# A change to a kernel

A Trainium2 kernel in raw Bass. Each change is traced through the code before it is run; then its result is given, and at the end why.

## The inputs

From the reference program:

~~~python
kernel_name = 'mk_vit_tower_d1_tok_img1024_r4_e381e9'
~~~

The reference program's inputs, by name, type and shape:

~~~text
x: float32 [64, 3, 96, 96]
L0_tok_W: float32 [256, 768]
L0_tok_b: float32 [256]
L0_tok_cls_token: float32 [1, 1, 256]
L0_tok_pos_embedding: float32 [1, 37, 256]
L0_attn_Wq: float32 [256, 1024]
L0_attn_bq: float32 [1024]
L0_attn_Wk: float32 [256, 1024]
L0_attn_bk: float32 [1024]
L0_attn_Wv: float32 [256, 1024]
L0_attn_bv: float32 [1024]
L0_attn_Wo: float32 [1024, 256]
L0_attn_bo: float32 [256]
L0_ffn_q_node_w: float32 [15, 256]
L0_ffn_q_node_b: float32 [15]
L0_ffn_q_w1: float32 [16, 256, 64]
L0_ffn_q_b1: float32 [16, 64]
L0_ffn_q_w2: float32 [16, 64, 256]
L0_ffn_q_b2: float32 [16, 256]
L0_ffn_k_node_w: float32 [15, 256]
L0_ffn_k_node_b: float32 [15]
L0_ffn_k_w1: float32 [16, 256, 64]
L0_ffn_k_b1: float32 [16, 64]
L0_ffn_k_w2: float32 [16, 64, 256]
L0_ffn_k_b2: float32 [16, 256]
L0_ffn_v_node_w: float32 [15, 256]
L0_ffn_v_node_b: float32 [15]
L0_ffn_v_w1: float32 [16, 256, 64]
L0_ffn_v_b1: float32 [16, 64]
L0_ffn_v_w2: float32 [16, 64, 256]
L0_ffn_v_b2: float32 [16, 256]
~~~

## The kernel

This version passes the check below. Parts that the changes do not touch are left out, as marked.

~~~python
import concourse.bass as bass
from concourse import mybir
from contextlib import ExitStack
import numpy as np
IMAGES, CHANNELS, SIDE, PATCH, D = 64, 3, 96, 16, 256
PATCHES = (SIDE // PATCH) ** 2
PER_TILE = 3
ROWS = PER_TILE * (PATCHES + 1) + 1
TILES = -(-IMAGES // PER_TILE)
GT = 4
GROUPS = -(-TILES // GT)
TAIL = TILES - GT * (GROUPS - 1)
W = GT * ROWS
KX = CHANNELS * PATCH * PATCH // 128
KD = D // 128
HEADS, HD = 16, 64
PAIRS = HEADS // 2
# ... lines 18 to 27 left out
WT = 2 * GT * KX * ROWS
WQ = WT + 2 * KX * D
WSIZE = 2 * KD * INNER
WK, WV, WO = WQ + WSIZE, WQ + 2 * WSIZE, WQ + 3 * WSIZE
ARENA = WO + WSIZE
W1 = [0, WQ, WV]
W2 = [WSIZE, WK, WO]
STAGE = 1024
NODE_W = -1
PIECES, _at = [], 0
_HALVES = [(w, WSIZE // 2, half * STAGE, STAGE) for half in range(2) for w in (WV, WQ, WK, WO)]
_TREES = [(w, WSIZE // 2, half * STAGE, STAGE) for t in range(TREES) for w in (W1[t], W2[t]) for half in range(2)]
for _dst, _size, _off, _n in [(WT, KX * D, 0, STAGE), (WT, KX * D, STAGE, KX * D - STAGE), *_HALVES,
                              (NODE_W, KD * 128, 0, KD * 128), *_TREES]:
    PIECES.append((_at, _n, _dst, _size, _off))
    _at += _n
WT_PIECES = 2
HALF_PIECES = 4
P1_PIECES = WT_PIECES + 2 * HALF_PIECES + 1
SLOTS = 4
EARLY = P1_PIECES + 4
CONSTS = 4
# ... lines 50 to 55 stand in the diff
    R = ROWS
    HW = GT * R // 2
    with ExitStack() as ctx:
        def sb(name, shape, dt=f32):
            return ctx.enter_context(nc.sbuf_tensor("sb_" + name, shape, dt))
        def sem(name):
            return ctx.enter_context(nc.semaphore(name))
        arena = sb("arena", [128, ARENA], f32r)
        node_w = sb("node_w", [128, 2, KD, 128], f32r)
        xT = sb("xT", [128, 2, KD, W], f32r)
        pairT = sb("pairT", [128, 3, 2, W], f32r)
        e_sb = sb("e_sb", [128, TREES, HID], bf16)
        b2_sb = sb("b2_sb", [128, TREES, D], f32r)
        routeT = sb("routeT", [128, W], bf16)
        selT = sb("selT", [128, W], f32r)
        bitsT = sb("bitsT", [128, W], bf16)
        steer_sb = sb("steer_sb", [128, 256], bf16)
        x_raw = sb("x_raw", [128, GT, KX * R])
        x_flat = x_raw[:, :, :].rearrange("p t n -> p (t n)")
        h_all = sb("h_all", [128, TILES, D])
        xn = sb("xn", [R, GT, D])
        q_pad = sb("q_pad", [128, 2, 2, GT, 2, R], f32r)
        k_high = sb("k_high", [128, 2, W], f32r)
        v_sb = sb("v_sb", [128, 2, GT, D])
        s_sb = sb("s_sb", [128, 2, GT, 2 * R])
        bv_sb = sb("bv_sb", [R, INNER])
        bo_sb = sb("bo_sb", [R, D])
        pos_sb = sb("pos_sb", [R, D])
        mask_sb = sb("mask_sb", [R, R])
        maskb_sb = sb("maskb_sb", [R, R])
        id_sb = sb("id_sb", [128, 128])
# ... lines 87 to 93 stand in the diff
        var2 = sb("var2", [R, TILES])
        std2 = sb("std2", [R, TILES])
        rstd2 = sb("rstd2", [R, TILES])
        neg_max = sb("neg_max", [R, GT])
        row_sum = sb("row_sum", [R, GT])
        row_inv = sb("row_inv", [R, GT])
        h_stage = h_all[:, 3 * GT:5 * GT, :].rearrange("p t n -> p (t n)")
        k_low = pairT[:, 2, :, :]
        first_stage = h_all[:, GT:5 * GT, :].rearrange("p t n -> p (t n)")
        v_stage = v_sb[:, :, :, :].rearrange("p a t n -> p a (t n)")
        s_stage = s_sb[:, :, :, :].rearrange("p a t n -> p (a t n)")
        qT = x_flat[:, 0:2 * KD * W].rearrange("p (z k w) -> p z k w", z=2, k=KD)
        soft_in = s_sb[0:R, 0, 0:2, :].rearrange("p a b -> p (a b)")
        probs = s_sb[0:R, 0, 2:4, :].rearrange("p a b -> p (a b)")
        probsT = s_sb[0:R, 1, 0:2, :].rearrange("p a b -> p (a b)")
        v2 = v_sb[0:R, 0, :, :]
        out_sb = v_sb[0:R, 1, :, :]
        banks = [ctx.enter_context(nc.psum_tensor(f"bank{i}", [128, 512], f32)) for i in range(8)]
        ring = banks[0:2]
        wo_acc = banks[2:4]
        s_ps = banks[4:6]
# ... lines 115 to 126 left out
        staged = [sem(f"staged{i}") for i in range(SLOTS)]
# ... lines 128 to 132 left out
        x_lo = sem("x_lo")
        tok_done = sem("tok_done")
        h_ready = sem("h_ready")
        stat_step = sem("stat_step")
# ... lines 137 to 145 left out
        v_ready = sem("v_ready")
        q_done = sem("q_done")
# ... lines 148 to 150 left out
        k_done = sem("k_done")
        k_ready = sem("k_ready")
# ... lines 153 to 158 left out
        h2_ready = sem("h2_ready")
# ... lines 160 to 181 left out
        def part(base, size, low):
            return arena[:, base + low * size:base + (low + 1) * size]
        def tok_w(k, low):
            return part(WT, KX * D, low)[:, k * D:(k + 1) * D]
        def in_w(base, k, c, n, low):
            at = c // 512 * STAGE + k * 512 + c % 512
            return part(base, KD * INNER, low)[:, at:at + n]
        def out_w(base, c, m, n, low):
            return part(base, CH * D, low)[:, c * D + m:c * D + m + n]
# ... lines 191 to 195 left out
        def slot(i):
            n = PIECES[i][1]
            if i < P1_PIECES:
                at, arrived, turn = i % SLOTS, staged, i // SLOTS + 1
                dst = first_stage[:, at * STAGE:at * STAGE + n]
            elif i < EARLY:
                at, arrived, turn = (i - P1_PIECES) % 2, staged2, (i - P1_PIECES) // 2 + 1
                dst = x_flat[:, at * STAGE:at * STAGE + n]
            else:
                at, arrived, turn = (i - EARLY) % 2, staged3, (i - EARLY) // 2 + 1
                dst = (v_stage[:, 1, 0:n], s_stage[:, 0:n])[at]
            return dst, arrived[at], 16 * turn
        PRODUCTS = [(0, 0), (0, 1), (1, 0)]
        def tiles_of(g, lo, n):
            return bass.ds(g * GT + lo, n)
        def embed_bank(nt, tp):
            return ring[tp if nt == GT else 1]
# ... lines 213 to 220 stand in the diff
            return (i,) if first_group(g) and j <= 5 else ()
        def for_groups(eng, body):
            body(0, GT, GT)
            with eng.Fori(1, GROUPS - 2) as g:
                body(g, GT, GT)
            body(GROUPS - 2, GT, TAIL)
            body(GROUPS - 1, TAIL, 0)
        block = ctx.enter_context(nc.Block())
        @block.sync
        def _(sp):
            def load_x(g, half):
                sp.dma_start(x_raw[:, 2 * half:2 * half + 2, :],
                             x[tiles_of(g, 2 * half, 2), :, :].rearrange("t p n -> p t n")).then_inc(x_loaded[half], 16)
            def load_piece(i):
                at, n, _, _, _ = PIECES[i]
                dst, arrived, _ = slot(i)
                if SLOTS <= i < P1_PIECES:
                    sp.wait_ge(piece_lo, i + 1 - SLOTS)
                if P1_PIECES + 2 <= i < EARLY or i >= EARLY + 2:
                    sp.wait_ge(piece_lo, i - 1)
                sp.dma_start(dst, weights[:, at:at + n]).then_inc(arrived, 16)
            load_piece(0)
            load_x(0, 0)
            load_piece(1)
            load_x(0, 1)
            for i in range(WT_PIECES, SLOTS):
                load_piece(i)
# ... lines 248 to 258 stand in the diff
            sp.wait_ge(x_lo, 2 * (GROUPS - 1))
            load_x(GROUPS - 1, 0)
            sp.wait_ge(x_lo, 2 * (GROUPS - 1) + 1)
            for i in range(P1_PIECES, EARLY):
                load_piece(i)
            sp.wait_ge(o_done, PAIRS * (2 * (GROUPS - 1) + TAIL // 2))
            for i in range(EARLY, len(PIECES)):
                load_piece(i)
            def store(g, nt):
                sp.wait_ge(out_ready, 2 * g + nt // 2)
                sp.dma_start(out[tiles_of(g, 0, nt), :, :].rearrange("t p n -> p t n"),
                             out_sb[:, 0:nt, :]).then_inc(stored, 16)
            with sp.Fori(0, GROUPS - 1) as g:
                store(g, GT)
            store(GROUPS - 1, TAIL)
            sp.wait_ge(stored, 16 * GROUPS)
        @block.gpsimd
        def _(pool):
            nc.gpsimd.memset(q_pad[:, :, :, :, :, :].bitcast(f32), 0.0).then_inc(prelude, 1)
            def split_biases():
                b1_raw = h_stage[0:TREES, 0:HID]
                b2_raw = h_stage[:, STAGE:STAGE + TREES * D]
# ... lines 281 to 305 left out
            def add_bo(g, nt):
                pool.wait_ge(xn_ready, g + 1)
                h = h_all[0:R, tiles_of(g, 0, nt), :]
                nc.gpsimd.tensor_tensor(h, h, bo_sb[:, :].unsqueeze(1).to_broadcast([R, nt, D]), ALU.add).then_inc(bo_added, 1)
            def x_split_lo(g, half):
                pool.wait_ge(x_hi, 2 * g + half + 1)
                n = 2 * KX * R
                nc.gpsimd.tensor_tensor(arena[:, XLO + half * n:XLO + (half + 1) * n],
                                        x_raw[:, 2 * half:2 * half + 2, :].rearrange("p t n -> p (t n)"),
                                        arena[:, XHI + half * n:XHI + (half + 1) * n].bitcast(f32),
                                        ALU.subtract).then_inc(x_lo, 1)
# ... lines 317 to 321 left out
            with pool.Fori(2, GROUPS - 1) as g:
# ... lines 323 to 337 left out
            def normalise(g, nt):
                pool.wait_ge(rstd2_ready, g + 1)
                pool.wait_ge(t_done, KD * (GROUPS + g))
                cut = tiles_of(g, 0, nt)
                nc.gpsimd.tensor_tensor(xn[:, 0:nt, :], h_all[0:R, cut, :], mean2[:, cut].unsqueeze(2).to_broadcast([R, nt, D]),
                                        ALU.subtract).then_inc(centred, 1)
                pool.wait_ge(centred, g + 1)
                nc.gpsimd.tensor_tensor(xn[:, 0:nt, :], xn[:, 0:nt, :], rstd2[:, cut].unsqueeze(2).to_broadcast([R, nt, D]),
# ... lines 346 to 349 left out
            pool.wait_ge(tok_done, 2 * (GROUPS - 1) + TAIL // 2)
# ... lines 351 to 354 left out
            with pool.Fori(1, GROUPS - 1) as g:
# ... lines 356 to 358 left out
        def _(act):
# ... lines 360 to 363 left out
            def x_split_hi(g, half):
                act.wait_ge(x_loaded[half], 16 * (g + 1))
                if not first_group(g):
                    act.wait_ge(tok_done, 2 * g)
# ... lines 368 to 371 left out
            def root(g, nt):
                act.wait_ge(var_ready, g + 1)
                nc.scalar.activation(std[:, 0:nt], mv[:, 0:nt, 1], ACT.Sqrt).then_inc(std_ready, 1)
            def transposed_hi(n, nt):
                for k in range(KD):
                    act.wait_ge(t_done, KD * n + k + 1)
                    nc.scalar.activation(xT[:, 0, k, 0:nt * R], ring[k][:, 0:nt * R], ACT.Copy).then_inc(xT_hi, 1)
            def q_evac_hi(g, nt, j):
                act.wait_ge(q_done, PAIRS * g + j + 1)
# ... lines 381 to 388 left out
            def k_evac_hi(g, nt, j):
                act.wait_ge(k_done, PAIRS * g + j + 1)
# ... lines 391 to 397 left out
                    for half in range(2):
                        rows = slice(HD * half, HD * (half + 1))
                        src = o_ps[tp][rows, 0:2 * HW].rearrange("p (t h r) -> p t h r", t=2, h=2)
                        last = nc.scalar.activation(
                            pairT[rows, j % 2, 0, tp * HW:(tp + 1) * HW].rearrange("p (t r) -> p t r", r=R),
                            src[:, :, half, :], ACT.Copy)
                    last.then_inc(o_hi, 1)
            for i in (0, 1):
                split_hi(i)
                x_split_hi(0, i)
            for i in range(2, 6):
                split_hi(i)
            root(0, GT)
            transposed_hi(0, GT)
# ... lines 412 to 418 stand in the diff
                    for i in late_pieces(g, j):
# ... lines 420 to 436 stand in the diff
                nc.scalar.activation(std2[:, tiles_of(g, 0, nt)], var2[:, tiles_of(g, 0, nt)], ACT.Sqrt).then_inc(std2_ready, 1)
            for_groups(act, attention)
            root2(GROUPS - 1, TAIL)
            def hidden_hi(g, nt, s):
                act.wait_ge(up_done, 3 * CH * g + s + 1)
                if s >= 3:
                    act.wait_ge(down_done, 3 * CH * g + s - 2)
                nc.scalar.activation(pairT[:, s % 3, 0, 0:nt * R], hid_ps[s % 3][:, 0:nt * R], ACT.Relu).then_inc(hid_hi, 1)
            def probs_out(g, nt):
                act.wait_ge(pt_done, g + 1)
                nc.scalar.activation(probsT[:, 0:nt * R], ring[1][0:R, 0:nt * R], ACT.Copy).then_inc(pt_ready, 1)
            def ffn(g, nt, nxt, first=False):
                for s in range(TREES * CH + 2):
                    if s < TREES * CH:
                        hidden_hi(g, nt, s)
                    if first and s % 2 == 0 and EARLY + s // 2 < len(PIECES):
                        if s == 0:
                            act.wait_ge(piece_lo, EARLY)
                            act.wait_ge(q_done, PAIRS * GROUPS)
                            act.wait_ge(k_done, PAIRS * GROUPS)
# ... lines 457 to 477 left out
            with act.Fori(1, GROUPS - 2) as g:
                ffn(g, GT, GT)
            ffn(GROUPS - 2, GT, TAIL)
            ffn(GROUPS - 1, TAIL, 0)
            exps(GROUPS - 1, TAIL)
            probs_out(GROUPS - 1, TAIL)
        @block.vector
        def _(dve):
            def split_lo(i):
                src, _, _ = slot(i)
                dve.wait_ge(piece_hi, i + 1)
                nc.vector.tensor_tensor(piece_dst(i, 1), src, piece_dst(i, 0).bitcast(f32),
                                        ALU.subtract).then_inc(piece_lo, 1)
            def x_split_lo(g, half):
                dve.wait_ge(x_hi, 2 * g + half + 1)
                n = 2 * KX * R
                nc.vector.tensor_tensor(arena[:, XLO + half * n:XLO + (half + 1) * n],
# ... lines 495 to 524 stand in the diff
                    last = nc.vector.tensor_scalar(xn[:, t, :], h_all[0:R, tiles_of(g, t, 1), :].rearrange("p t n -> p (t n)"),
                                                   mv[:, t, 0:1], rstd[:, t:t + 1], ALU.subtract, ALU.mult)
                last.then_inc(xn_ready, 1)
            def transposed_lo(n, nt):
                for k in range(KD):
                    dve.wait_ge(xT_hi, KD * n + k + 1)
                    nc.vector.tensor_tensor(xT[:, 1, k, 0:nt * R], ring[k][:, 0:nt * R],
                                            xT[:, 0, k, 0:nt * R].bitcast(f32), ALU.subtract).then_inc(xT_lo, 1)
            def v_evac(g, nt, quarter, tp):
                if quarter >= 2:
                    dve.wait_ge(o_done, 2 * PAIRS * g + nt // 2 * (2 * quarter - 2))
                dve.wait_ge(v_done, PAIRS * g + nt // 2 * quarter + tp + 1)
                nc.vector.tensor_tensor(v_sb[0:R, quarter % 2, 2 * tp:2 * tp + 2, :],
                                        v_bank(nt, quarter, tp)[0:R, :].rearrange("p (t n) -> p t n", t=2),
                                        bv_sb[:, quarter * D:(quarter + 1) * D].unsqueeze(1).to_broadcast([R, 2, D]),
                                        ALU.add).then_inc(v_ready, 1)
            def q_evac_lo(g, nt, j):
                dve.wait_ge(q_hi, PAIRS * g + j + 1)
                for half in range(2):
                    rows = slice(HD * half, HD * (half + 1))
                    last = nc.vector.scalar_tensor_tensor(q_pad[rows, 1, j % 2, 0:nt, half, :],
# ... lines 546 to 548 left out
                                                          ALU.add, ALU.subtract)
                last.then_inc(q_ready, 1)
            def k_evac_lo(g, nt, j):
                dve.wait_ge(k_hi, PAIRS * g + j + 1)
                nc.vector.scalar_tensor_tensor(k_low[:, j % 2, 0:nt * R], qk_banks(nt, j)[1][:, 0:nt * R],
                                               cols_sb[:, PAIRS + j:PAIRS + j + 1], k_high[:, j % 2, 0:nt * R].bitcast(f32),
                                               ALU.add, ALU.subtract).then_inc(k_ready, 1)
            def s_evac(g, nt, j):
                if j >= 2:
                    dve.wait_ge(o_done, 2 * PAIRS * g + nt // 2 * (j - 1))
                for tp in range(nt // 2):
                    dve.wait_ge(s_done, 2 * PAIRS * g + nt // 2 * j + tp + 1)
                    nc.vector.tensor_tensor(s_sb[0:R, j % 2, 2 * tp:2 * tp + 2, :].rearrange("p t (h r) -> p (t h) r", h=2),
                                            s_ps[tp][0:R, 0:2 * HW].rearrange("p (b r) -> p b r", r=R),
                                            mask_sb[:, :].unsqueeze(1).to_broadcast([R, 4, R]), ALU.mult).then_inc(s_ready, 1)
# ... lines 564 to 568 left out
                        src = o_ps[tp][rows, 0:2 * HW].rearrange("p (t h r) -> p t h r", t=2, h=2)
                        cut = slice(tp * HW, (tp + 1) * HW)
                        last = nc.vector.tensor_tensor(
                            pairT[rows, j % 2, 1, cut].rearrange("p (t r) -> p t r", r=R), src[:, :, half, :],
                            pairT[rows, j % 2, 0, cut].bitcast(f32).rearrange("p (t r) -> p t r", r=R), ALU.subtract)
                    last.then_inc(o_lo, 1)
            def residual(g, nt):
                dve.wait_ge(wo_done, PAIRS * (g + 1))
                dve.wait_ge(bo_added, g + 1)
                for tp in range(nt // 2):
                    h = h_all[0:R, tiles_of(g, 2 * tp, 2), :]
                    nc.vector.tensor_tensor(h, wo_acc[tp][0:R, :].rearrange("p (t n) -> p t n", t=2), h, ALU.add).then_inc(h2_ready, 1)
            def moments2(g, nt):
                dve.wait_ge(h2_ready, 2 * g + nt // 2)
                nc.vector.memset(bearer[:, 0:1], 0.0)
# ... lines 584 to 590 stand in the diff
                    last = nc.vector.bn_aggr(mv[:, t, :], stats[:, t, :])
                last.then_inc(stat_step, 1)
                dve.wait_ge(stat_step, base + 2)
                nc.vector.tensor_copy(mean2[:, tiles_of(g, 0, nt)], mv[:, 0:nt, 0])
                nc.vector.tensor_scalar(var2[:, tiles_of(g, 0, nt)], mv[:, 0:nt, 1], EPS, None, ALU.add).then_inc(var2_ready, 1)
            def invert2(g, nt):
                dve.wait_ge(std2_ready, g + 1)
                nc.vector.reciprocal(rstd2[:, tiles_of(g, 0, nt)], std2[:, tiles_of(g, 0, nt)]).then_inc(rstd2_ready, 1)
            def route_bits(g, nt):
                dve.wait_ge(score_done, g + 1)
                nc.vector.tensor_scalar(bitsT[:, 0:nt * R], side[:, 0:nt * R], cols_sb[:, 2 * PAIRS:2 * PAIRS + 1], 0.0,
                                        ALU.add, ALU.is_ge).then_inc(bits_ready, 1)
            def route(g, nt):
                for n, (dst, src) in enumerate(((routeT, ring[1]), (selT, side))):
                    dve.wait_ge(count_done, 2 * g + n + 1)
                    nc.vector.tensor_scalar(dst[:, 0:nt * R], src[:, 0:nt * R], cols_sb[:, 2 * PAIRS + 1 + n:2 * PAIRS + 2 + n],
                                            None, ALU.is_ge).then_inc(route_ready, 1)
            for i in (0, 1):
                split_lo(i)
                x_split_lo(0, i)
            for i in (2, 3):
                split_lo(i)
# ... lines 613 to 619 stand in the diff
            transposed_lo(0, GT)
            split_lo(5)
            dve.wait_ge(consts2, 16 * CONSTS2)
            for tp in range(2):
                v_evac(0, GT, 0, tp)
# ... lines 625 to 631 stand in the diff
                                v_evac(g, nt, j // 2, tp)
                        if j == 5 and nxt:
                            if first_group(g):
# ... lines 635 to 641 stand in the diff
                        transposed_lo(g + 1, nxt or GT)
                    if j < PAIRS + 1:
# ... lines 644 to 671 stand in the diff
            moments2(GROUPS - 1, TAIL)
            invert2(GROUPS - 1, TAIL)
            def hidden_lo(g, nt, s):
                dve.wait_ge(hid_hi, 3 * CH * g + s + 1)
                nc.vector.scalar_tensor_tensor(pairT[:, s % 3, 1, 0:nt * R], hid_ps[s % 3][:, 0:nt * R], 0.0,
                                               pairT[:, s % 3, 0, 0:nt * R].bitcast(f32), ALU.max, ALU.subtract).then_inc(hid_lo, 1)
            def softmax_in(g, nt):
                dve.wait_ge(att_done, g + 1)
                nc.vector.scalar_tensor_tensor(soft_in[:, 0:nt * R].rearrange("p (t r) -> p t r", r=R),
                                               ring[0][0:R, 0:nt * R].rearrange("p (t r) -> p t r", r=R), float(D) ** -0.5,
                                               maskb_sb[:, :].unsqueeze(1).to_broadcast([R, nt, R]),
                                               ALU.mult, ALU.add).then_inc(soft_step, 1)
                dve.wait_ge(soft_step, 3 * g + 1)
                nc.vector.tensor_reduce(row_inv[:, 0:nt], soft_in[:, 0:nt * R].rearrange("p (t r) -> p t r", r=R),
# ... lines 686 to 688 left out
            def finish(g, nt):
# ... lines 690 to 692 left out
                if not first_group(g):
                    dve.wait_ge(stored, 16 * g)
                for tp in range(nt // 2):
                    dve.wait_ge(av_done, 2 * g + tp + 1)
                    for t in (2 * tp, 2 * tp + 1):
                        last = nc.vector.scalar_tensor_tensor(out_sb[:, t, :], ring[tp][0:R, t % 2 * D:(t % 2 + 1) * D],
                                                              row_inv[:, t:t + 1],
                                                              h_all[0:R, tiles_of(g, t, 1), :].rearrange("p t n -> p (t n)"),
                                                              ALU.mult, ALU.add)
# ... lines 702 to 720 left out
            with dve.Fori(1, GROUPS - 2) as g:
# ... lines 722 to 727 left out
        def _(pe):
            def embed(g, nt):
                for t in range(nt):
                    if t % 2 == 0:
                        pe.wait_ge(x_lo, 2 * g + t // 2 + 1)
                    for k in range(KX):
                        if first_group(g) and t == 0 and k * D % STAGE == 0:
                            pe.wait_ge(piece_lo, k * D // STAGE + 1)
                        for n, (a, b) in enumerate(PRODUCTS):
                            at = (XLO if a else XHI) + t * KX * R + k * R
                            last = nc.tensor.matmul(embed_bank(nt, t // 2)[0:R, t % 2 * D:(t % 2 + 1) * D], arena[:, at:at + R],
                                                    tok_w(k, b), start=(k == n == 0), stop=(k == KX - 1 and n == 2),
                                                    skip_group_check=True)
                    if t % 2:
                        last.then_inc(tok_done, 1)
            def turn(n, nt):
                pe.wait_ge(xn_ready, n + 1)
                for k in range(KD):
                    for t in range(nt):
                        last = nc.tensor.transpose(ring[k][:, t * R:(t + 1) * R], xn[:, t, k * 128:(k + 1) * 128],
                                                   id_sb[0:R, 0:R])
                    last.then_inc(t_done, 1)
            def values(g, nt, quarter, tp):
                bank = v_bank(nt, quarter, tp)
                if quarter == 0:
# ... lines 753 to 760 stand in the diff
                    n = 0
                    for k in range(KD):
                        for a, b in PRODUCTS:
                            last = nc.tensor.matmul(bank[0:R, t % 2 * D:(t % 2 + 1) * D],
                                                    xT[:, a, k, t * R:(t + 1) * R], in_w(WV, k, quarter * D, D, b),
                                                    start=(n == 0), stop=(n == 5), skip_group_check=True)
                            n += 1
                last.then_inc(v_done, 1)
            def project(nt, j, which, base, done):
                bank = qk_banks(nt, j)[which]
                n = 0
                for k in range(KD):
                    for a, b in PRODUCTS:
                        last = nc.tensor.matmul(bank[:, 0:nt * R], in_w(base, k, 128 * j, 128, a),
# ... lines 775 to 787 stand in the diff
                for t in range(nt):
                    if t % 2 == 0:
                        if j:
                            pe.wait_ge(s_ready, 2 * PAIRS * g + nt // 2 * (j - 1) + t // 2 + 1)
                    for n, (a, b) in enumerate(PRODUCTS):
                        last = nc.tensor.matmul(s_ps[t // 2][0:R, t % 2 * 2 * R:(t % 2 + 1) * 2 * R],
                                                (k_low if a else k_high)[:, j % 2, t * R:(t + 1) * R],
                                                q_pad[:, b, j % 2, t, :, :].rearrange("p h r -> p (h r)"),
                                                start=(n == 0), stop=(n == 2), skip_group_check=True)
                    if t % 2:
                        last.then_inc(s_done, 1)
            def mix(g, nt, j):
                pe.wait_ge(v_ready, PAIRS * g + nt // 2 * (j // 2 + 1))
                for t in range(nt):
# ... lines 802 to 810 left out
            def project_out(g, nt, j):
                pe.wait_ge(o_lo, 2 * PAIRS * g + nt // 2 * (j + 1))
                if j == 0 and not first_group(g):
                    pe.wait_ge(h2_ready, 2 * g)
                for t in range(nt):
                    for n, (a, b) in enumerate(PRODUCTS):
                        last = nc.tensor.matmul(wo_acc[t // 2][0:R, t % 2 * D:(t % 2 + 1) * D],
                                                pairT[:, j % 2, a, t * R:(t + 1) * R], out_w(WO, j, 0, D, b),
# ... lines 819 to 821 left out
            def node_scores(g, nt):
                if first_group(g):
# ... lines 824 to 829 left out
                                                start=(n == 0), stop=(n == 5))
                        n += 1
                last.then_inc(score_done, 1)
            def path_counts(g, nt):
                pe.wait_ge(bits_ready, g + 1)
                nc.tensor.matmul(ring[1][:, 0:nt * R], steer_sb[:, 0:128], bitsT[:, 0:nt * R],
                                 start=True, stop=True).then_inc(count_done, 1)
                nc.tensor.matmul(side[:, 0:nt * R], steer_sb[:, 128:256], bitsT[:, 0:nt * R],
                                 start=True, stop=True).then_inc(count_done, 1)
            embed(0, GT)
            pe.wait_ge(consts, 16 * CONSTS)
            turn(0, GT)
            pe.wait_ge(prelude, 1)
            pe.wait_ge(piece_lo, WT_PIECES + 1)
# ... lines 844 to 854 stand in the diff
                        pe.wait_ge(piece_lo, WT_PIECES + (HALF_PIECES if j > 3 else 0) + 4)
                    if j < PAIRS:
                        if j % 2 == 0:
                            for tp in range(nt // 2):
                                values(g, nt, j // 2, tp)
                        if j == 5 and nxt:
                            pe.wait_ge(q_ready, PAIRS * g + j)
# ... lines 862 to 871 stand in the diff
                            pe.wait_ge(q_ready, PAIRS * g + j)
                        project(nt, j, 0, WQ, q_done)
# ... lines 874 to 883 stand in the diff
                            pe.wait_ge(k_ready, PAIRS * g + j)
                        project(nt, j, 1, WK, k_done)
                    if j == 8:
                        pe.wait_ge(q_ready, PAIRS * (g + 1))
                        pe.wait_ge(k_ready, PAIRS * (g + 1))
                        turn(g + 1, nxt or GT)
# ... lines 890 to 908 stand in the diff
            def up(g, nt, s):
                tree, c = s // CH, s % CH
                if s >= 3:
                    pe.wait_ge(hid_lo, 3 * CH * g + s - 2)
                elif not first_group(g):
                    pe.wait_ge(hid_lo, 3 * CH * g)
                n = 0
                for k in range(KD):
                    for a, b in PRODUCTS:
                        nc.tensor.matmul(hid_ps[s % 3][:, 0:nt * R], in_w(W1[tree], k, 128 * c, 128, a),
                                         xT[:, b, k, 0:nt * R], start=(n == 0), stop=False)
                        n += 1
                if s == 0:
                    pe.wait_ge(route_ready, 2 * g + 2)
                nc.tensor.matmul(hid_ps[s % 3][:, 0:nt * R], e_sb[:, tree, 128 * c:128 * (c + 1)], routeT[:, 0:nt * R],
                                 start=False, stop=True).then_inc(up_done, 1)
            def down_step(g, nt, s):
# ... lines 926 to 929 left out
                elif c == 0 and not first_group(g):
# ... lines 931 to 940 left out
                else:
                    for t in range(nt):
                        acc = down[t // 2][0:R, t % 2 * D:(t % 2 + 1) * D]
                        for n, (a, b) in enumerate(PRODUCTS):
                            last = nc.tensor.matmul(acc, pairT[:, s % 3, a, t * R:(t + 1) * R], out_w(W2[tree], c, 0, D, b),
# ... lines 946 to 950 left out
            def attend(g, nt):
                pe.wait_ge(down_q, 2 * (g + 1))
                for t in range(nt):
                    for k in range(KD):
                        last = nc.tensor.matmul(ring[0][0:R, t * R:(t + 1) * R], qT[:, 0, k, t * R:(t + 1) * R],
# ... lines 956 to 958 left out
            def turn_probs(g, nt):
                pe.wait_ge(exp_ready, g + 1)
                for t in range(nt):
                    last = nc.tensor.transpose(ring[1][0:R, t * R:(t + 1) * R], probs[:, t * R:(t + 1) * R], id_sb[0:R, 0:R])
                last.then_inc(pt_done, 1)
            def weigh(g, nt):
                pe.wait_ge(pt_ready, g + 1)
                pe.wait_ge(down_v, g + 1)
                for t in range(nt):
                    last = nc.tensor.matmul(ring[t // 2][0:R, t % 2 * D:(t % 2 + 1) * D], probsT[:, t * R:(t + 1) * R],
# ... lines 969 to 972 left out
            def ffn(g, nt, nxt, first=False):
                for s in range(TREES * CH + 2):
# ... lines 975 to 978 left out
                    if first and s == 2:
                        pe.wait_ge(h2_ready, 2 * (GROUPS - 1) + TAIL // 2)
# ... lines 981 to 995 left out
                elif not first:
# ... lines 997 to 1001 left out
            with pe.Fori(1, GROUPS - 2) as g:
# ... lines 1003 to 1007 left out
def launch_arrays(i):
# ... lines 1009 to 1025 left out
    attn = {WQ: by_halves(i["L0_attn_Wq"]), WK: by_halves(i["L0_attn_Wk"]), WV: by_halves(i["L0_attn_Wv"]),
            WO: chunks(i["L0_attn_Wo"])}
    ffn = {}
    for t, c in enumerate(trees):
        ffn[W1[t]] = by_halves(i[f"L0_ffn_{c}_w1"].transpose(1, 0, 2).reshape(D, HID))
        ffn[W2[t]] = chunks(i[f"L0_ffn_{c}_w2"].reshape(HID, D))
# ... lines 1032 to 1035 left out
    pos = np.zeros((2, ROWS, D), f)
# ... lines 1037 to 1063 left out
    b2 = np.zeros((128, TREES, D), f)
# ... lines 1065 to 1074 left out
def kernel(**inputs):
# ... lines 1076 to 1080 left out
    out = nc.dram_tensor("out", (TILES, ROWS, D), mybir.dt.float32, kind="ExternalOutput").ap()
    build_program(nc, *args.values(), out)
    got = run_bass_kernel_spmd(nc, [arrays], core_ids=[0]).results[0]["out"]
    patch_rows, real = PER_TILE * PATCHES, PER_TILE * (PATCHES + 1)
    patches = got[:, :patch_rows].reshape(TILES * PER_TILE, PATCHES, D)
    return np.concatenate([got[:, patch_rows:real].reshape(TILES * PER_TILE, 1, D), patches], 1)[:IMAGES]
~~~

## The check

Each version is built for the chip and then run in the instruction-level simulator with its race detector on. The run must end, and the outputs must be finite and agree with the reference within bounds. A version can fail by a data race, a semaphore race, a deadlock, NaN or inf, wrong values, a read of memory that it has not written, or a refusal by the build. The simulator fills memory that was never written with NaN and refuses most reads of bytes that still belong to an earlier tile.

## Change 1, to the kernel above

~~~diff
--- before.py
+++ after.py
@@ -50,6 +50,8 @@
 CONSTS2 = 5
 def first_group(g):
     return isinstance(g, int) and g == 0
+def before_tail(g):
+    return isinstance(g, int) and g == GROUPS - 2
 def build_program(nc, x, weights, pos, tok, ident, mask, mask_bias, bv, bo, cols, e_mask, b1, b2, steer, out):
     f32, f32r, bf16 = mybir.dt.float32, mybir.dt.float32r, mybir.dt.bfloat16
     ALU, ACT, AX = mybir.AluOpType, mybir.ActivationFunctionType, mybir.AxisListType
@@ -87,7 +89,7 @@
         cols_sb = sb("cols_sb", [128, 2 * PAIRS + 3])
         stats = sb("stats", [R, GT, 6])
         mv = sb("mv", [R, GT, 2])
-        bearer = sb("bearer", [R, 2])
+        bearer = sb("bearer", [R, 3])
         std = sb("std", [R, GT])
         rstd = sb("rstd", [R, GT])
         mean2 = sb("mean2", [R, TILES])
@@ -213,8 +215,10 @@
         def v_bank(nt, quarter, tp):
             if nt == GT:
                 return ring[tp]
-            return wo_acc[1] if quarter else ring[1]
+            return wo_acc[1] if quarter >= 2 else ring[1]
         def qk_banks(nt, j):
+            if j == 0:
+                return s_ps[0], s_ps[1]
             return (s_ps[1], o_ps[1]) if nt < GT and j % 2 else (ring[0], ring[1])
         def late_pieces(g, j):
             i = P1_PIECES - 5 + j - 1
@@ -248,11 +252,15 @@
             for dst, src in ((pos_sb, pos), (xn[:, 0, :], tok), (id_sb, ident), (cols_sb, cols)):
                 sp.dma_start(dst[:, :], src[:, :]).then_inc(consts, 16)
             for i in range(SLOTS, P1_PIECES):
+                if i == 2 * SLOTS:
+                    sp.wait_ge(x_lo, 2)
+                    load_x(1, 0)
+                    load_x(1, 1)
                 load_piece(i)
                 if i == SLOTS:
                     for dst, src in ((bo_sb, bo), (bv_sb, bv), (mask_sb, mask), (maskb_sb, mask_bias), (steer_sb, steer)):
                         sp.dma_start(dst[:, :], src[:, :]).then_inc(consts2, 16)
-            with sp.Fori(1, GROUPS - 1) as g:
+            with sp.Fori(2, GROUPS - 1) as g:
                 sp.wait_ge(x_lo, 2 * g)
                 load_x(g, 0)
                 load_x(g, 1)
@@ -412,7 +420,7 @@
             q_evac_hi(0, GT, 0)
             k_evac_hi(0, GT, 0)
             def attention(g, nt, nxt):
-                for j in range(1, PAIRS + 3):
+                for j in range(1, PAIRS + 2):
                     if j < PAIRS:
                         q_evac_hi(g, nt, j)
                         k_evac_hi(g, nt, j)
@@ -420,17 +428,16 @@
                         split_hi(i)
                     if j in (1, 2) and 2 * (j - 1) < nxt:
                         x_split_hi(g + 1, j - 1)
-                    if j == 7 and nxt:
-                        root(g + 1, nxt)
                     if j == 8:
                         transposed_hi(g + 1, nxt or GT)
-                    if 2 <= j < PAIRS + 2:
+                    if j >= 2:
                         o_evac_hi(g, nt, j - 2)
-                    if j == 3 and not first_group(g):
+                    if j == 4 and not first_group(g):
                         root2(g - 1, GT)
+                    if j == 6 and nxt:
+                        root(g + 1, nxt)
                     if j == PAIRS + 1 and nxt:
                         q_evac_hi(g + 1, nxt, 0)
-                    if j == PAIRS + 2 and nxt:
                         k_evac_hi(g + 1, nxt, 0)
             def root2(g, nt):
                 act.wait_ge(var2_ready, g + 1)
@@ -495,30 +502,33 @@
                                         x_raw[:, 2 * half:2 * half + 2, :].rearrange("p t n -> p (t n)"),
                                         arena[:, XHI + half * n:XHI + (half + 1) * n].bitcast(f32),
                                         ALU.subtract).then_inc(x_lo, 1)
-            def embed(g, nt):
-                for tp in range(nt // 2):
-                    dve.wait_ge(tok_done, 2 * g + tp + 1)
-                    nc.vector.tensor_tensor(h_all[0:R, tiles_of(g, 2 * tp, 2), :],
-                                            embed_bank(nt, tp)[0:R, :].rearrange("p (t n) -> p t n", t=2),
-                                            pos_sb[:, :].unsqueeze(1).to_broadcast([R, 2, D]), ALU.add).then_inc(h_ready, 1)
-            def moments(g, nt):
-                base = 0 if first_group(g) else 5 * g - 2
-                dve.wait_ge(h_ready, 2 * g + nt // 2)
-                nc.vector.memset(bearer[:, 0:1], 0.0)
-                for t in range(nt):
+            def embed(g, nt, tp):
+                dve.wait_ge(tok_done, 2 * g + tp + 1)
+                nc.vector.tensor_tensor(h_all[0:R, tiles_of(g, 2 * tp, 2), :],
+                                        embed_bank(nt, tp)[0:R, :].rearrange("p (t n) -> p t n", t=2),
+                                        pos_sb[:, :].unsqueeze(1).to_broadcast([R, 2, D]), ALU.add).then_inc(h_ready, 1)
+            def half_moments(g, tp):
+                dve.wait_ge(h_ready, 2 * g + tp + 1)
+                nc.vector.memset(bearer[:, tp:tp + 1], 0.0)
+                for t in (2 * tp, 2 * tp + 1):
                     last = nc.vector.bn_stats(stats[:, t, :], h_all[0:R, tiles_of(g, t, 1), :].rearrange("p t n -> p (t n)"))
                 last.then_inc(stat_step, 1)
-                dve.wait_ge(stat_step, base + 1)
-                nc.vector.memset(bearer[:, 1:2], 0.0)
+            def moments(g, nt):
+                base = 2 if first_group(g) else 6 * g - 2 + nt // 2
+                if not first_group(g):
+                    for tp in range(nt // 2):
+                        half_moments(g, tp)
+                dve.wait_ge(stat_step, base)
+                nc.vector.memset(bearer[:, 2:3], 0.0)
                 for t in range(nt):
                     last = nc.vector.bn_aggr(mv[:, t, :], stats[:, t, :])
                 last.then_inc(stat_step, 1)
-                dve.wait_ge(stat_step, base + 2)
+                dve.wait_ge(stat_step, base + 1)
                 nc.vector.tensor_scalar(mv[:, 0:nt, 1], mv[:, 0:nt, 1], EPS, None, ALU.add).then_inc(var_ready, 1)
             def normalise(g, nt):
                 dve.wait_ge(std_ready, g + 1)
                 nc.vector.reciprocal(rstd[:, 0:nt], std[:, 0:nt]).then_inc(stat_step, 1)
-                dve.wait_ge(stat_step, 3 if first_group(g) else 5 * g + 1)
+                dve.wait_ge(stat_step, 4 if first_group(g) else 6 * g + nt // 2)
                 if not first_group(g):
                     dve.wait_ge(t_done, KD * g)
                 for t in range(nt):
@@ -584,7 +594,7 @@
                 for t in range(nt):
                     last = nc.vector.bn_stats(stats[:, t, :], h_all[0:R, tiles_of(g, t, 1), :].rearrange("p t n -> p (t n)"))
                 last.then_inc(stat_step, 1)
-                base = 5 * g + (6 if nt == GT else 3)
+                base = 6 * g + (3 if nt < GT else 7 if before_tail(g) else 8)
                 dve.wait_ge(stat_step, base + 1)
                 nc.vector.memset(bearer[:, 1:2], 0.0)
                 for t in range(nt):
@@ -613,7 +623,9 @@
             dve.wait_ge(consts, 16 * CONSTS)
             nc.vector.tensor_tensor(pos_sb[:, :], pos_sb[:, :], xn[:, 0, :], ALU.add).then_inc(pos_ready, 1)
             dve.wait_ge(pos_ready, 1)
-            embed(0, GT)
+            for tp in range(2):
+                embed(0, GT, tp)
+                half_moments(0, tp)
             moments(0, GT)
             normalise(0, GT)
             split_lo(4)
@@ -625,7 +637,7 @@
             q_evac_lo(0, GT, 0)
             k_evac_lo(0, GT, 0)
             def attention(g, nt, nxt):
-                for j in range(1, PAIRS + 3):
+                for j in range(1, PAIRS + 2):
                     if j < PAIRS:
                         if j % 2 == 0:
                             for tp in range(nt // 2):
@@ -635,7 +647,8 @@
                                 dve.wait_ge(piece_lo, P1_PIECES - 2)
                             else:
                                 dve.wait_ge(bias_rows, 16 * 3 * TREES)
-                            embed(g + 1, nxt)
+                            for tp in range(nxt // 2):
+                                embed(g + 1, nxt, tp)
                         q_evac_lo(g, nt, j)
                         k_evac_lo(g, nt, j)
                     if j == 8:
@@ -644,28 +657,26 @@
                         s_evac(g, nt, j - 1)
                     for i in late_pieces(g, j):
                         split_lo(i)
-                    if j == 1 and not first_group(g):
+                    if j == 2 and not first_group(g):
                         residual(g - 1, GT)
+                    if j == 6 and nxt:
+                        moments(g + 1, nxt)
                     if j == 7 and nxt:
                         normalise(g + 1, nxt)
                     if j == PAIRS + 1 and nxt:
-                        v_evac(g + 1, nxt, 0, 0)
+                        for tp in range(nxt // 2):
+                            v_evac(g + 1, nxt, 0, tp)
                     elif j == PAIRS + 1:
                         route_bits(0, GT)
-                    if 2 <= j < PAIRS + 2:
+                    if j >= 2:
                         o_evac_lo(g, nt, j - 2)
                     if j == PAIRS + 1 and nxt:
                         q_evac_lo(g + 1, nxt, 0)
-                    if j == PAIRS + 2 and nxt:
-                        if nxt == GT:
-                            v_evac(g + 1, nxt, 0, 1)
                         k_evac_lo(g + 1, nxt, 0)
-                    if j == 2 and not first_group(g):
+                    if j == 3 and not first_group(g):
                         moments2(g - 1, GT)
-                    if j == 4 and not first_group(g):
+                    if j == 5 and not first_group(g):
                         invert2(g - 1, GT)
-                    if j == 6 and nxt:
-                        moments(g + 1, nxt)
             for_groups(dve, attention)
             route(0, GT)
             residual(GROUPS - 1, TAIL)
@@ -753,8 +764,6 @@
                     pe.wait_ge(xT_lo, KD * (g + 1))
                 elif nt == GT:
                     pe.wait_ge(k_ready if tp else q_ready, PAIRS * g + 2 * quarter)
-                elif quarter == 1:
-                    pe.wait_ge(h2_ready, 2 * g)
                 else:
                     pe.wait_ge(v_ready, PAIRS * g + quarter)
                 for t in (2 * tp, 2 * tp + 1):
@@ -775,13 +784,6 @@
                                                 xT[:, b, k, 0:nt * R], start=(n == 0), stop=(n == 5))
                         n += 1
                 last.then_inc(done, 1)
-            def project_q0(g, nt):
-                if nt == GT:
-                    pe.wait_ge(v_ready, PAIRS * g + 1)
-                project(nt, 0, 0, WQ, q_done)
-            def project_k0(g, nt):
-                pe.wait_ge(v_ready, PAIRS * g + nt // 2)
-                project(nt, 0, 1, WK, k_done)
             def scores(g, nt, j):
                 pe.wait_ge(q_ready, PAIRS * g + j + 1)
                 pe.wait_ge(k_ready, PAIRS * g + j + 1)
@@ -844,11 +846,11 @@
             for tp in range(2):
                 values(0, GT, 0, tp)
             pe.wait_ge(piece_lo, WT_PIECES + 2)
-            project_q0(0, GT)
+            project(GT, 0, 0, WQ, q_done)
             pe.wait_ge(piece_lo, WT_PIECES + 3)
-            project_k0(0, GT)
+            project(GT, 0, 1, WK, k_done)
             def attention(g, nt, nxt):
-                for j in range(1, PAIRS + 3):
+                for j in range(1, PAIRS + 2):
                     if first_group(g) and j == PAIRS // 2:
                         pe.wait_ge(piece_lo, WT_PIECES + HALF_PIECES + 3)
                     if first_group(g) and j in (3, 3 + PAIRS // 2):
@@ -862,10 +864,12 @@
                             pe.wait_ge(k_ready, PAIRS * g + j)
                             embed(g + 1, nxt)
                         if nt < GT:
-                            if j >= 2:
+                            if j == 1:
+                                pe.wait_ge(k_ready, PAIRS * g + 1)
+                            elif j >= 3:
                                 pe.wait_ge(q_ready, PAIRS * g + j - 1)
-                        elif j % 2 == 0:
-                            pe.wait_ge(v_ready, PAIRS * g + j + 1)
+                        elif j < 2 or j % 2 == 0:
+                            pe.wait_ge(v_ready, PAIRS * g + j // 2 * 2 + 1)
                         elif j == 5 and nxt == GT:
                             pe.wait_ge(h_ready, 2 * (g + 1) + 1)
                         else:
@@ -874,10 +878,12 @@
                         if j == 1 and not first_group(g):
                             project_out(g - 1, GT, PAIRS - 1)
                         if nt < GT:
-                            if j >= 2:
+                            if j == 2:
+                                pe.wait_ge(v_ready, PAIRS * g + 2)
+                            elif j >= 3:
                                 pe.wait_ge(k_ready, PAIRS * g + j - 1)
-                        elif j % 2 == 0:
-                            pe.wait_ge(v_ready, PAIRS * g + j + 2)
+                        elif j < 2 or j % 2 == 0:
+                            pe.wait_ge(v_ready, PAIRS * g + j // 2 * 2 + 2)
                         elif j == 5 and nxt:
                             pe.wait_ge(h_ready, 2 * (g + 1) + nxt // 2)
                         else:
@@ -890,19 +896,18 @@
                     if j < PAIRS + 1:
                         scores(g, nt, j - 1)
                     if j == PAIRS + 1 and nxt:
-                        values(g + 1, nxt, 0, 0)
+                        for tp in range(nxt // 2):
+                            values(g + 1, nxt, 0, tp)
                     elif j == PAIRS + 1:
                         node_scores(0, GT)
-                    if 2 <= j < PAIRS + 2:
+                    if j >= 2:
                         mix(g, nt, j - 2)
                     if j == PAIRS + 1 and nxt:
-                        project_q0(g + 1, nxt)
-                    if 3 <= j < PAIRS + 2:
+                        project(nxt, 0, 0, WQ, q_done)
+                    if j >= 3:
                         project_out(g, nt, j - 3)
-                    if j == PAIRS + 2 and nxt:
-                        if nxt == GT:
-                            values(g + 1, nxt, 0, 1)
-                        project_k0(g + 1, nxt)
+                    if j == PAIRS + 1 and nxt:
+                        project(nxt, 0, 1, WK, k_done)
             for_groups(pe, attention)
             path_counts(0, GT)
             project_out(GROUPS - 1, TAIL, PAIRS - 1)
~~~

### Trace

1. The diff, hunk by hunk.
- `before_tail` is new.
- `bearer` grows from 2 to 3 columns.
- `v_bank`: tail quarter 1 moves from `wo_acc[1]` to `ring[1]`. `qk_banks`: j == 0 moves to `s_ps[0], s_ps[1]`.
- SP: `load_x(1, ·)` moves before piece 8 behind `x_lo` 2, and the Fori starts at 2.
- ACT: 9 trips of j. `root` is at j 6, `root2` at 4, and Q0/K0 evacuation at 9.
- DVE: `embed` per tp, `half_moments`, and new `stat_step` targets.
- DVE `moments2`: new base.
- DVE prologue: embeds and half moments interleave.
- DVE attention: `residual` at 2, `moments2` at 3, `invert2` at 5, `moments` at 6, and both v_evacs at 9.
- PE: the `h2_ready` wait in `values` is gone, as are `project_q0`/`project_k0` with their `v_ready` waits. Q/K bank waits change, and Q0/K0 move to j 9.

2. Constants: TILES 22, GROUPS 6, TAIL 2, ROWS 112, W 448, PAIRS 8, P1_PIECES 11. Visible SBUF tensors with CH 8 and HID 1024 come to: arena 99328, h_all 22528, xT 7168, pairT 10752, node_w 2048, x_raw 10752, xn 4096, q_pad 14336, k_high 3584, v_sb 8192, s_sb 7168, bv 4096, bo and pos 2048, two masks 896, id 512, e_sb 6144, b2 3072, route/sel/bits/steer 4096, and about 650 of small ones. That is about 211,470 of about 212,800 bytes. The growth is 4 bytes in a 12-byte row, so it fits even if unpadded.

3. SP. Can `load_x(1, ·)` overwrite x_raw early? `x_lo` 2 comes from DVE's `x_split_lo(0,1)`, which waits `x_hi`, so both readers are finished and `x_loaded` stands at 16 in each half. Can SP block? DVE reaches `x_lo` 2 using only pieces 0 and 1. Pieces 8, 9 and 10 then need `piece_lo` 5, 6, 7, as before. The Fori covers g 2, 3, 4 with waits 4, 6, 8, and the last group waits 10. Every group is loaded once. ACT's `x_split_hi(1,0)` at j 1 still waits `tok_done` 2 before overwriting XHI.

4. `stat_step`, all groups. Group 0: half moments give 1, 2; `moments` waits 2, gives 3, waits 3; the reciprocal gives 4, waited as 4.
- attention(0), moments(1): 5, 6; base 6-2+2 = 6; 7; reciprocal 8 = 6+2.
- attention(1): moments2(0) base 8 gives 9, 10; moments(2) gives 12 with base 12; 13; 14 = 12+2.
- attention(4): start 26 = 6·3+8; moments2(3) gives 28; moments(5, nt 2) adds one half: 29 = 30-2+1; 30; reciprocal 31 = 30+1.
- attention(5): moments2(4), where `before_tail(4)` holds, base 24+7 = 31; ends 33. moments2(5): base 30+3 = 33.

In the Fori, g-1 is no int but runs 0 to 2, so 8 is right. All agree.

5. Statistics buffers. `moments2` at j 3 reads mv; `invert2` at j 5 waits `std2_ready`, which follows `var2_ready`, before `moments` at j 6 rewrites mv. `root` reads mv and `normalise` waits `std_ready` before the next rewrite. bn_aggr's reads of stats are closed by the base+1 or base+2 wait. `half_moments` waits `h_ready` 2g+tp+1, matching one increment per embed; group 5 gives 11. Bearer columns are written in both routines with `stat_step` waits between, and nobody reads them.

6. Q0/K0 in s_ps. Could PE overwrite scores(7) before `s_evac(7)` reads them? At j 9 `mix(g, nt, 7)` precedes both projects and consumes s_sb of pair 7; its inner wait is in left-out lines, yet that operand is produced only by the s_evac whose `s_ready` counts both tps. Next, `scores(g+1, 0)` has no `s_ready` wait but waits `q_ready` and `k_ready` 8g+1, which follow ACT's hi and DVE's lo reads. s_ps is free then.

7. Ring for GT groups. values(·,0) waits all of `xT_lo`, so the turn is read out. j 1: Q waits `v_ready` 8g+1, K waits 8g+2, matching ring[0] and ring[1]. j 2: values wait `q_ready`/`k_ready` 8g+2; projects wait `v_ready` 8g+3 and 8g+4. j 3: 8g+3 of q and k. j 5: embed waits 8g+5, and the projects wait `h_ready`; with nxt 2 embed uses only ring[1], so Q may wait `q_ready`. j 8: turn waits 8g+8. Group 0's dropped v_ready waits are covered because Q0/K0 no longer touch ring.

8. Tail, g = 5.
- j 1: Q1 to s_ps[1] waits `k_ready` 41, so K0 is out. K1 goes to o_ps[1] without its own wait; is the old mix output there read? Between the two projects `project_out(4, GT, 7)` waits `o_lo` 64+16 = 80, the final count of group 4. Closed.
- j 2: values quarter 1 to ring[1] wait `v_ready` 41. Q2 to ring[0] has no wait, but ring[0] last held the turn, released by `xT_lo`. K2 to ring[1] waits 42.
- j 3: q and k 42 cover Q1 and K1.
- j 4: quarter 2 goes to wo_acc[1] with the `h2_ready` wait removed. Has residual(4) read that bank? `project_out(5, 2, 0)` at j 3 waits `h2_ready` 10, both halves of group 4, ahead on the same PE queue. Then q and k 43 cover Q2/K2.
- j 6: quarter 3 waits `v_ready` 43, matching quarter 2. Tail project_out writes only wo_acc[0].

9. SBUF reuse at j 9. v_evac(g+1, 0, ·) writes v_sb[0], last read by mix(5). DVE's o_evac_lo(5) at j 7 follows that mix through `o_hi` and `o_done`. v_sb[1] is rewritten at the next j 2, after o_evac_lo(7). q_pad and k slot 0 were last read by scores(6), issued before the project whose `q_done`/`k_done` gates the write; the Trainium skill states that matmuls complete in program order.

10. Deadlock. j 2: residual needs `wo_done` from PE j 1. j 3: PE needs `h2_ready` from DVE j 2. root2 (ACT j 4) needs DVE j 3; invert2 (DVE j 5) needs ACT j 4. DVE moments at j 6 precedes ACT root at the end of j 6, and DVE normalise at j 7 follows it. j 9: PE values, mix, Q, project_out(6), K; ACT o, q, k; DVE v, v, o, q, k. project_out(6) needs o_evac_lo(6) from j 8. No cycle appears.

11. Forecast: each count and bank handover closes. The riskiest access is tail quarter 2 writing `wo_acc[1]` at j 4, closed by `if j == 0 and not first_group(g): pe.wait_ge(h2_ready, 2 * g)` in `project_out` at j 3. What remains open is only mix's left-out wait on `s_ready`. A pass is expected.

Verdict before the run: it passes the check (chance of passing: 90 in 100).

### Result

The version passed the check.

## Why change 1 passed

A near version deadlocked:

~~~text
DeadlockException: Deadlock detected!
simulate(): machine quiescent with 21 timeline(s) still parked — deadlock:
  core 0 I-118: parked on SemWait { wait: SyncWait { sync_type: semaphore, id: 142, ant_name: Some("o_done"), wait_mode: sem_ge_imm, wait_value: Some(88), wait_reg: None }, receive_overhead_ns: 0 }
  core 0 I-2111: parked on SemWait { wait: SyncWait { sync_type: semaphore, id: 123, ant_name: Some("stat_step"), wait_mode: sem_ge_imm, wait_value: Some(33), wait_reg: None }, receive_overhead_ns: 7 }
[cut]
~~~

From that version to this one:

~~~diff
--- before.py
+++ after.py
@@ -51,4 +51,6 @@
 def first_group(g):
     return isinstance(g, int) and g == 0
+def before_tail(g):
+    return isinstance(g, int) and g == GROUPS - 2
 def build_program(nc, x, weights, pos, tok, ident, mask, mask_bias, bv, bo, cols, e_mask, b1, b2, steer, out):
     f32, f32r, bf16 = mybir.dt.float32, mybir.dt.float32r, mybir.dt.bfloat16
@@ -593,5 +595,5 @@
                     last = nc.vector.bn_stats(stats[:, t, :], h_all[0:R, tiles_of(g, t, 1), :].rearrange("p t n -> p (t n)"))
                 last.then_inc(stat_step, 1)
-                base = 6 * g + (8 if nt == GT else 3)
+                base = 6 * g + (3 if nt < GT else 7 if before_tail(g) else 8)
                 dve.wait_ge(stat_step, base + 1)
                 nc.vector.memset(bearer[:, 1:2], 0.0)
~~~

Every `stat_step` wait must equal a total that DVE itself has reached by then. A full group adds 6 in steady state: two half moments, one `bn_aggr`, one reciprocal, and two from `moments2`. Group 5 has `TAIL` 2, so `moments(5)` runs one half and attention(4) adds 5.

The count enters attention(4) at 26. `moments2(3)` brings it to 28, the single half to 29, `bn_aggr` to 30 and the reciprocal to 31. In attention(5), `moments2(4)` raises it to 32 with `bn_stats`, and only later to 33 with `bn_aggr`. The line `base = 6 * g + (3 if nt < GT else 7 if before_tail(g) else 8)` gives 31, so the waits are 32 and 33. `moments2(5)` has base 33 and waits 34 and 35.

The near version used 8 for every full group, so base was 32. Its first wait asked for 33 while the count stood at 32, and the increment to 33 sits behind that wait on the same engine. The message shows `stat_step` parked at 33. The `o_done` wait for 88 is SP's `PAIRS * (2 * (GROUPS - 1) + TAIL // 2)`, likely a consequence. The rule, that a wait above every reachable increment never ends, follows from the code and is confirmed by the message.

On a chip. No chip run of this version is shown, and a pass in the simulator leaves that open.

The trace in hindsight. The forecast was right. Step 4 decided it: it recounts `stat_step` through group 5 and lands on 31 and then 33, with `before_tail(4)` giving base 31, exactly where the near version hung. Step 11 names another place as riskiest, the tail's `wo_acc[1]` handover; its counts hold (`h2_ready` 10 at j 3), but the near run points to `stat_step`.

Step 11 is false in "What remains open is only mix's left-out wait": step 9's order "through `o_hi` and `o_done`" also rests on unprinted waits at the heads of the two o evacuations. Step 6 rests on mix's unprinted wait. Step 6 also misstates a count: `scores(g+1, 0)` waits for `PAIRS * (g + 1) + 1`, which is 8g+9; 8g+1 is the count for `scores(g, nt, 0)`, and the argument holds with the right number. Step 1 is inexact in "Q0/K0 move to j 9": Q0 was already projected at j 9, and only K0 moved there from j 10. The pass settles both doubts for the simulator only.

To carry over. When a change splits a step into halves, so that a full group and a shorter tail group add different numbers of increments to one cumulative semaphore, recount each wait from the last full group through the tail. Include routines that run one group late.
